# A change to a kernel

A Trainium2 kernel in raw Bass. Each change is traced through the code before it is run; then its result is given, and at the end why.

## The inputs

From the reference program:

~~~python
kernel_name = 'mk_gnn_resnorm_d4_gnn_r8_03eb74'
~~~

The reference program's inputs, by name, type and shape:

~~~text
x: float32 [1250, 1024]
src: int32 [21250]
dst: int32 [21250]
edge_type_8: int32 [21250]
L0_gnn_W: float32 [1024, 1024]
L0_gnn_b: float32 [1024]
L1_gnn_W_self0: float32 [1024, 1024]
L1_gnn_W_neigh0: float32 [1024, 1024]
L1_gnn_b0: float32 [1024]
L1_gnn_W_self1: float32 [1024, 1024]
L1_gnn_W_neigh1: float32 [1024, 1024]
L1_gnn_b1: float32 [1024]
L2_gnn_rms_w: float32 [1024]
L2_gnn_W_down: float32 [1024, 256]
L2_gnn_Wl: float32 [256, 256]
L2_gnn_Wr: float32 [256, 256]
L2_gnn_att: float32 [4, 64]
L2_gnn_W_up: float32 [256, 1024]
L3_gnn_weight: float32 [8, 1024, 1024]
L3_gnn_root: float32 [1024, 1024]
L3_gnn_bias: float32 [1024]
L3_gnn_w_gate: float32 [2048, 1024]
L3_gnn_b_gate: float32 [1024]
~~~

## The kernel

This version passes the check below. Parts that the changes do not touch are left out, as marked.

~~~python
from contextlib import ExitStack
import concourse.bass as bass
from concourse import mybir
F32 = mybir.dt.float32
F32R = mybir.dt.float32r
F16 = mybir.dt.float16
I32 = mybir.dt.int32
U16 = mybir.dt.uint16
ALU = mybir.AluOpType
ACT = mybir.ActivationFunctionType
AX = mybir.AxisListType
N = 1250
D = 1024
NT = 10
EP = 128
ET = 167
E_LAST = 41
NREL = 8
ROWS = [128] * 9 + [98]
CH = [(0, 418), (418, 416), (834, 416)]
TPAD = 1280
# ... lines 22 to 28 left out
NX, NL, NZ, NB, NPT, LAG = 4, 4, 10, 3, 11, 5
NG, LAST_B = 3, (ET - 1) // NB
# ... lines 31 to 51 left out
NPAD = TILES * 128
# ... lines 53 to 66 left out
class Signal:
    counted = False
    def __init__(self, h, step=1):
        self.h, self.step, self.n, self.at, self.total = h, step, 0, {}, 0
    def tick(self, *key):
        self.n += self.step
        self.at[key] = self.n
        return self.h, self.step
    def __call__(self, *key):
        return self.h, self.at[key] if Signal.counted else self.at.get(key, 0)
    def now(self):
        return self.h, self.n
class Banks:
# ... lines 80 to 90 left out
    def empty(self, *key):
        return self.out[self.former[key]] if Signal.counted else self.out[None]
    def at(self, *key):
        return self.tiles[self.of.get(key, 0)]
    def taken_out(self, signal, *key):
        h, step = signal.tick("bank", *key)
        self.out[key] = signal.now()
        return h, step
# ... lines 99 to 101 left out
    def wait_ge(self, h, v):
        if v > self.seen.get(h, 0):
            self.seen[h] = v
            self.e.wait_ge(h, v)
# ... lines 106 to 119 left out
def program(nc, x, xt, src, dst, ety, w0, b0, ws0, wn0, bb0, ws1, wn1, bb1, rmsw, wdown, wl, wr, att, wup, wupt,
            wslab, wroot, bias, wgx, wgu, bgate, out):
    ctx = ExitStack()
    with ctx:
        def at(name, shape, dt, kb):
            return nc.alloc_sbuf_tensor_at(name, shape, dt, offset=BASE + int(kb * KB))
        def dram(name, shape, dt=F32):
            return nc.dram_tensor(name, shape, dt, kind="Internal").ap()
        T0 = [dram(f"T0_{i}", (TPAD, N), U16) for i in range(3)]
# ... lines 129 to 135 left out
        EM = dram("EM", (TPAD, N * 4))
# ... lines 137 to 145 left out
        signals = []
        def steps(name):
            s = Signal(ctx.enter_context(nc.semaphore(name)))
            signals.append(s)
            return s
        def landed(name):
            s = Signal(ctx.enter_context(nc.semaphore(name)), 16)
            signals.append(s)
            return s
        P, V, A, G = steps("tensor_done"), steps("vector_done"), steps("scalar_done"), steps("gpsimd_done")
        edges, types, t0_fill0, b_in = landed("edges"), landed("types"), landed("t0_fill0"), landed("b_in")
        paced = [landed(f"paced{i}") for i in range(2)]
        em_fill, t0_add = landed("em_fill"), [landed(f"t0_add{i}") for i in range(3)]
        ct_out, pt_fill, gi_out = landed("ct_out"), landed("pt_fill"), landed("gi_out")
        ct_in, pt_put, cg_in = ([landed(f"{n}{i}") for i in range(2)] for n in ("ct_in", "pt_put", "cg_in"))
        recs_in, oh_out = landed("recs_in"), [landed(f"oh_out{i}") for i in range(2)]
        oh_in, rows_y = [landed(f"oh_in{i}") for i in range(NOH)], [landed(f"rows_y{i}") for i in range(NGB)]
        slab_in, bd_out = [landed(f"slab_in{i}") for i in range(NSLAB // 3)], landed("bd_out")
        x_in, x1_out = [landed(f"x_in{i}") for i in range(NX)], [landed(f"x1_out{i}") for i in range(NX)]
        w_in, t_out = [landed(f"w_in{i}") for i in range(2)], [landed(f"t_out{i}") for i in range(5)]
        t_in, h_in = [landed(f"t_in{i}") for i in range(5)], [landed(f"h_in{i}") for i in range(NL)]
        z_in, x2_out = [landed(f"z_in{i}") for i in range(NZ)], [landed(f"x2_out{i}") for i in range(NZ)]
        rf_in, vf_out = [landed(f"rf_in{i}") for i in range(6)], [landed(f"vf_out{i}") for i in range(3)]
        up_in = landed("up_in")
        ww_in = [[landed(f"ww_in{layer}{i}") for i in range(2)] for layer in range(2)]
        wd_in, wlr_in, xl_out, ed_out = landed("wd_in"), landed("wlr_in"), landed("xl_out"), landed("ed_out")
        slab_w, u_out = [landed(f"slab_w{i}") for i in range(6)], [landed(f"u_out{i}") for i in range(NU)]
        u_in, v_in = [landed(f"u_in{i}") for i in range(NUB)], [landed(f"v_in{i}") for i in range(2)]
        y_out, x3_out = [landed(f"y_out{i}") for i in range(NYB)], [landed(f"x3_out{i}") for i in range(2)]
        rows_in, em_put = [landed(f"rows_in{i}") for i in range(NG)], landed("em_put")
        dg_in = landed("dg_in")
        em_in = [landed(f"em_in{i}") for i in range(3)]
        wu_in, x2_in, bg_in = landed("wu_in"), landed("x2_in"), landed("bg_in")
        sx_in = landed("sx_in")
        late_in, zx_out = [landed(f"late_in{i}") for i in range(NLW)], [landed(f"zx_out{i}") for i in range(NZX)]
        xr_in = [landed(f"xr_in{i}") for i in range(3)]
        zx_in, out_put = [landed(f"zx_in{i}") for i in range(3)], [landed(f"out_put{i}") for i in range(3)]
        pairs = [ctx.enter_context(nc.psum_tensor(f"ps{i}", [128, 1024], F32)) for i in range(4)]
        psum = Banks([pairs[i // 2][:, 512 * (i % 2):512 * (i % 2) + 512] for i in range(8)], P.h)
        ident = at("ident", [128, 128], F32, 0)
        lmask = at("lmask", [128, 128], F32, 0.5)
        zero_w = at("zero_w", [128, N], F32, 200.46875)
        zero_c = zero_w[:, 0:N // 2].bitcast(U16)
        bc = at("bc", [128, D], F32, 3)
        ei = at("ei", [EP, 3, ET], I32, 7)
        cnt = at("cnt", [EP, 2, ET], F32, 9)
        times = at("times", [EP, ET], U16, 16.4375)
        adr = at("adr", [EP, 2, ET], I32, 10.375)
        cg = at("cg", [EP, ET], F32, 9)
        dg = at("dg", [128, NT], F32, 17.96875)
        ef = at("ef", [EP, 3, ET], F32, 11.75)
        key = at("key", [EP, 2, ET], F32, 13.75)
        dup = at("dup", [EP, 2, ET], F32, 15.125)
        tt = [at(f"tt{i}", [128, 256], F32, 11.75 + i) for i in range(5)]
        trash_i = at("trash_i", [128, 2], I32, 17.5)
        trash = at("trash", [128, 2], F32, 17.53125)
        onesf = at("onesf", [128, 2], F32, 17.59375)
        rw = at("rw", [128, 8], F32, 17.625)
        brel = at("brel", [128, 8], F32, 17.65625)
        bg = at("bg", [128, 8], F32, 17.6875)
        ident16 = at("ident16", [128, 128], F16, 17.71875)
        deg = at("deg", [128, 10], F32, 17.96875)
        dis = at("dis", [128, 10], F32, 18.03125)
        dinv = at("dinv", [128, 10], F32, 18.09375)
        rms = at("rms", [128, 10], F32, 18.15625)
        t10 = at("t10", [128, 10], F32, 18.21875)
# ... lines 212 to 234 left out
        own = at("own", [128, 4], F32, 2.84375)
# ... lines 236 to 257 left out
        dgp = at("dgp", [128, NT, 4], F32, O + 143.75)
# ... lines 259 to 309 left out
        gl = [at(f"gl{i}", [EP, NB, 256], F32, O + 129 + NB * i) for i in range(NG)]
        gr = [at(f"gr{i}", [EP, NB, 256], F32, O + 139 + NB * i) for i in range(NG)]
        ee = at("ee", [EP, ET, 4], F32, O + 184.5)
# ... lines 313 to 344 left out
        on = [at(f"on{i}", [128, D], F32, O + 136 + 4 * i) for i in range(3)]
# ... lines 346 to 356 left out
        def tensor(pe):
# ... lines 358 to 367 left out
            def equal_keys(n, ts, room=5):
# ... lines 369 to 372 left out
                for m, t in enumerate(ts):
                    o = ps[0:EP, EP * m:EP * m + EP]
                    pe.matmul(o, ends16[:, 1, t:t + 1].broadcast_to([EP, EP]), nodes16[0:EP, 0:EP], start=True, stop=False)
                    i = pe.matmul(o, ends16[:, 0, t:t + 1].broadcast_to([EP, EP]), ident16[0:EP, 0:EP], start=False, stop=True)
                i.then_inc(*P.tick("eq", n, ts[0]))
            def degrees(c):
                if c == 0:
                    psum.take("degs", b=4)
                    w.wait_ge(*psum.empty("degs"))
                w.wait_ge(*V("oh", c))
                for m, t in enumerate(ONE_HOT[c]):
                    r = EP if c == 0 else EP - 1
                    i = pe.matmul(psum.at("degs")[0:32, 0:40], ohb[0:r, m, :], oha[0:r, m, :], start=(t == 0),
                                  stop=(t == ET - 1))
                i.then_inc(*P.tick("degs", c))
# ... lines 388 to 408 left out
                for m in range(2):
                    c = slice(128 * m, 128 * m + 128)
                    if k == 0:
                        ps = psum.take("fold", g, m, b=5 + (2 * g + m) % 3)
                        w.wait_ge(*psum.empty("fold", g, m))
                    ps, t = psum.at("fold", g, m), sf[q % 6]
                    pe.matmul(ps[:, :], ups[:, 0, k, c], t[:, 0, :], start=(k == 0), stop=False)
                    pe.matmul(ps[:, :], ups[:, 0, k, c], t[:, 1, :], start=False, stop=False)
                    i = pe.matmul(ps[:, :], ups[:, 1, k, c], t[:, 0, :], start=False, stop=(k == 7))
                    if k == 7:
                        i.then_inc(*P.tick("fold", g, m))
                    elif m == 1:
                        i.then_inc(*P.tick("sf", q))
                if k == 7:
                    P.at["sf", q] = P.n
            for groups in DUP0[:SPANS_FIRST]:
                for ts, _ in groups:
                    equal_keys(0, ts)
            ps = psum.take("wmean", n=5)
            w.wait_ge(*up_in("up"))
            w.wait_ge(*psum.empty("wmean"))
            sum_of(ps[:, 0:256], [(onesf[:, 0:1].broadcast_to([128, 128]), upt[:, k, :]) for k in range(8)]).then_inc(*P.tick("wmean"))
            for n in range(20):
                project(n)
                if n < 3:
                    for ts, _ in DUP0[SPANS_FIRST + n]:
                        equal_keys(0, ts)
                if 3 <= n < 15:
                    counts(n - 3)
                if 15 <= n < 19:
                    degrees(n - 15)
                if n == 19:
                    ps = psum.take("dega", b=4)
                    w.wait_ge(*V("dct"))
                    w.wait_ge(*psum.empty("dega"))
                    pe.matmul(ps[:, 0:40], spread[:, :], dct[:, :], start=True, stop=True).then_inc(*P.tick("dega"))
                for q in FOLD[n]:
                    fold(q)
            def turn_rows(stage, i, tile):
                r = ROWS[i]
                for h in range(2):
                    ps = psum.take(stage, i, h)
                    w.wait_ge(*psum.empty(stage, i, h))
                    turn(ps, [(ps[:, 128 * m:128 * m + r], tile[0:r, 512 * h + 128 * m:512 * h + 128 * m + 128],
                               ident[0:r, 0:r]) for m in range(4)]).then_inc(*P.tick(stage, i, h))
            def first_layer(i, j, k):
                r = ROWS[i]
                ps = psum.at("z", i, j)
                for q, y in enumerate((yhi, ylo)):
                    ins = pe.matmul(ps[0:r, :], bp[0:ROWS[k], k, 128 * i:128 * i + r],
                                    y[0:ROWS[k], k, 512 * j:512 * j + 512], start=(k == 0 and q == 0),
                                    stop=(k == NT - 1 and q == 1))
                if k == NT - 1:
                    ins.then_inc(*P.tick("z", i, j))
            for i in range(4):
                for j in range(2):
                    psum.take("z", i, j)
            for k in range(NT):
                w.wait_ge(*V("bp", k))
                for i in range(4):
                    for j in range(2):
# ... lines 470 to 478 left out
            def spread_weights(layer):
# ... lines 480 to 482 left out
                pe.matmul(ps[:, 0:2], wl_[0:2, layer, 2:3].broadcast_to([2, 128]), ident[0:2, 0:2], start=True, stop=True).then_inc(
# ... lines 484 to 519 left out
            for layer in range(2):
                for q in range(4):
# ... lines 522 to 540 left out
                    if layer == 0 and q == 1:
# ... lines 542 to 544 left out
                        pe.matmul(ps[:, 0:NBR], smx[0:NBR, NREL:].broadcast_to([NBR, 128]), ident[0:NBR, 0:NBR], start=True,
                                  stop=True).then_inc(*P.tick("bsc"))
                    if layer == 0 and q == 1:
# ... lines 548 to 551 left out
                        pe.matmul(ps[:, 16:16 + NT], onesf[:, 0:1].broadcast_to([128, 128]), rtot[:, :], start=True,
# ... lines 553 to 562 left out
                    if layer == 1 and q == 2:
# ... lines 564 to 566 left out
                        pe.matmul(ps[:, 0:1], wdm[0:1, 1:2].broadcast_to([1, 128]), ident[0:1, 0:1], start=True,
# ... lines 568 to 712 left out
            pe.matmul(ps[:, 0:3], smx[0:3, NREL:].broadcast_to([3, 128]), ident[0:3, 0:3], start=True,
# ... lines 714 to 767 left out
        def rsqrt(dve, w, y, v, t, *key):
            w.wait_ge(*A("sqrt", *key))
            dve.reciprocal(y, y).then_inc(*V.tick())
            w.wait_ge(*V.now())
            dve.tensor_tensor(t, v, y, ALU.mult).then_inc(*V.tick())
            w.wait_ge(*V.now())
            dve.tensor_tensor(t, t, y, ALU.mult).then_inc(*V.tick())
            w.wait_ge(*V.now())
            dve.tensor_scalar(out=t, in0=t, scalar1=-0.5, scalar2=1.5, op0=ALU.mult, op1=ALU.add).then_inc(*V.tick())
            w.wait_ge(*V.now())
            dve.tensor_tensor(y, y, t, ALU.mult).then_inc(*V.tick("rsqrt", *key))
        def rstd(dve, w, stage, i0, i1):
# ... lines 780 to 782 left out
            rsqrt(dve, w, rsd[:, i0:i1], vpe[:, i0:i1], nmr[:, i0:i1], stage, i0)
# ... lines 784 to 789 left out
        def vector(dve):
# ... lines 791 to 838 left out
            def low_fold(q):
# ... lines 840 to 842 left out
                dve.tensor_reduce(out=wmx[:, q:q + 1], in_=rf[q % 6][:, :], axis=AX.X, op=ALU.max,
# ... lines 844 to 866 left out
            def cell_hot(c):
# ... lines 868 to 876 left out
                for to, v, width in ((cell_a, key, 128), (cell_b, cnt, 80)):
                    dve.tensor_tensor(to[:, 0:n, :], v[:, 1, t0:t0 + n, None].broadcast_to([EP, n, width]),
                                      wide[:, None, 0:width].broadcast_to([EP, n, width]), ALU.is_equal).then_inc(
# ... lines 880 to 886 left out
            def sources():
                dve.tensor_reduce(out=own[:, :], in_=ident[:, :].rearrange("p (m b) -> p m b", m=4), axis=AX.X,
                                  op=ALU.add).then_inc(*V.tick())
                dve.tensor_copy(spread[:, :].rearrange("p (m b) -> p m b", m=4),
                                ident[0:32, None, 0:32].broadcast_to([32, 4, 32])).then_inc(*V.tick())
# ... lines 892 to 904 left out
            def one_hot(c):
                t0, n = ONE_HOT[c][0], len(ONE_HOT[c])
                if c > 0:
                    w.wait_ge(*P("degs", c - 1))
                w.wait_ge(*V.now())
                for to, m, width in ((oha, 1, 40), (ohb, 0, 32)):
                    dve.tensor_tensor(to[:, 0:n, :], sab[:, m, t0:t0 + n, None].broadcast_to([EP, n, width]),
                                      step[:, None, 0:width].broadcast_to([EP, n, width]), ALU.is_equal).then_inc(
                        *V.tick("oh", c))
            def largest_piece(layer, j):
                w.wait_ge(*ww_in[layer][j % 2](j))
                dve.tensor_reduce(out=wm[layer][:, j:j + 1], in_=ww_[layer][j % 2][:, :, :], axis=AX.XY, op=ALU.max,
                                  apply_absolute_value=True).then_inc(*V.tick("wm", layer, j))
            def largest_of(layer):
                w.wait_ge(*V.now())
                dve.tensor_reduce(out=wl_[:, layer, 0:2], in_=wm[layer][:, :].rearrange("p (n j) -> p n j", n=2), axis=AX.X,
# ... lines 921 to 932 left out
            dve.tensor_tensor(upt[:, :, :], upt[:, :, :], wmean[:, None, :].broadcast_to([128, 8, 256]),
                              ALU.subtract).then_inc(*V.tick("upt"))
            cells()
            def low_y(i):
                r = ROWS[i]
                for j in range(2):
                    c = slice(512 * j, 512 * j + 512)
                    w.wait_ge(*A("yhi", i, j))
                    dve.scalar_tensor_tensor(out=ylo[0:r, i, c], in0=yraw[0:r, i, c], scalar=dis[0:r, i:i + 1],
# ... lines 942 to 947 left out
            def whole_slab(k):
                r, s0, s2 = ROWS[k], slab[3 * k % NSLAB], slab[(3 * k + 2) % NSLAB]
                w.wait_ge(*V("slab1", k))
                if k == 1:
                    w.wait_ge(*P("fold", 2 * NFR - 1, 1))
                if k == 4:
                    for f in vf_out:
                        w.wait_ge(*f("last"))
                if k == 8:
                    w.wait_ge(*ct_out("ct"))
                dve.scalar_tensor_tensor(out=bp[0:r, k, :], in0=s0[0:r, :], scalar=1.0, in1=s2[0:r, :], op0=ALU.mult,
                                         op1=ALU.add, accum_out=dinv[0:r, k:k + 1]).then_inc(*V.tick("slab02", k))
                w.wait_ge(*V.now())
                blk = bp[0:r, k, 128 * k:128 * k + r]
                dve.tensor_tensor(blk, blk.bitcast(F32), ident[0:r, 0:r], ALU.add).then_inc(*V.tick("bp", k))
            for n in range(20):
                if n == 1:
                    w.wait_ge(*A("ups"))
                    dve.tensor_tensor(ups[:, 1, :, :], upt[:, :, :], ups[:, 0, :, :].bitcast(F32), ALU.subtract).then_inc(
                        *V.tick("ups"))
                for q in FOLD[n]:
                    low_fold(q)
                if n == 17:
                    w.wait_ge(*V.now())
                    dve.tensor_reduce(out=smx[:, 0:NBR], in_=wmx[:, :].rearrange("p (r q) -> p r q", r=NBR), axis=AX.X,
                                      op=ALU.max).then_inc(*V.tick("wmx"))
                    w.wait_ge(*V.now())
                    largest_of(0)
                if n == 18:
                    add_slabs(0)
                if n == 19:
                    whole_slab(0)
                project(n)
                if n < 3:
                    for ts, columns in DUP0[SPANS_FIRST + n]:
                        equal_keys(0, ts, columns)
                if 2 <= n < 10:
                    for j in (2 * n - 4, 2 * n - 3):
                        largest_piece(0, j)
                if 2 <= n < 14:
                    cell_hot(n - 2)
                if n == 15:
                    one_over_counts()
                if n == 10:
                    sources()
                if 14 <= n < 18:
                    one_hot(n - 14)
                if n == 18:
                    w.wait_ge(*P("degs", 3))
                    dve.tensor_copy(dct[:, :], psum.at("degs")[0:32, 0:40]).then_inc(*psum.taken_out(V, "degs"))
                    V.at["dct",] = V.n
            w.wait_ge(*P("dega"))
            dve.tensor_tensor(dgp[:, :, :], psum.at("dega")[:, 0:40].rearrange("p (i m) -> p i m", m=4),
                              own[:, None, :].broadcast_to([128, NT, 4]), ALU.mult).then_inc(*psum.taken_out(V, "dega"))
            w.wait_ge(*V.now())
            dve.tensor_reduce(out=deg[:, :], in_=dgp[:, :, :], axis=AX.X, op=ALU.add).then_inc(*V.tick())
            w.wait_ge(*V.now())
            dve.tensor_scalar(out=deg[:, :], in0=deg[:, :], scalar1=1.0, scalar2=None, op0=ALU.add).then_inc(*V.tick("deg"))
            rsqrt(dve, w, dis[:, :], deg[:, :], t10[:, :], "dis")
            w.wait_ge(*V("rsqrt", "dis"))
            for k in range(NT):
                if k > 0:
                    add_slabs(k)
                    whole_slab(k)
                low_y(k)
            w.wait_ge(*V("bp", 9))
            dve.tensor_scalar(out=dinv[:, 0:9], in0=dinv[:, 0:9], scalar1=1.0, scalar2=None, op0=ALU.max).then_inc(*V.tick())
            dve.tensor_scalar(out=dinv[0:98, 9:10], in0=dinv[0:98, 9:10], scalar1=1.0, scalar2=None,
                              op0=ALU.max).then_inc(*V.tick())
            w.wait_ge(*V.now())
            dve.reciprocal(dinv[:, 0:9], dinv[:, 0:9]).then_inc(*V.tick())
            dve.reciprocal(dinv[0:98, 9:10], dinv[0:98, 9:10]).then_inc(*V.tick("dinv"))
            def turned_rows(stage, i):
                r = ROWS[i]
                for h in range(2):
                    pv = four(psum.at(stage, i, h), r)
                    s = (slice(None), slice(4 * h, 4 * h + 4), slice(128 * i, 128 * i + r))
                    w.wait_ge(*A(stage, i, h))
                    t = psum.taken_out(V, stage, i, h)
                    V.at[stage, i] = V.n
                    if stage in ("x2T", "x3T"):
                        to = (x16 if stage == "x2T" else x3t)
                        f, c = slice(4 * h, 4 * h + 4), slice(128 * i, 128 * i + r)
                        dve.scalar_tensor_tensor(out=to[:, f, 1, c], in0=pv, scalar=XS, in1=to[:, f, 0, c], op0=ALU.mult,
                                                 op1=ALU.subtract).then_inc(*t)
                    else:
                        dve.scalar_tensor_tensor(out=xl16[s], in0=pv, scalar=XS if stage == "xT" else ssc[:, 1, 2:3],
                                                 in1=xh16[s], op0=ALU.mult, op1=ALU.subtract).then_inc(*t)
            def largest_over_rows(layer):
                w.wait_ge(*P("wl", layer))
                dve.tensor_reduce(out=wl_[0:2, layer, 2:3], in_=psum.at("wl", layer)[0:2, 0:128], axis=AX.X, op=ALU.max).then_inc(
# ... lines 1039 to 1072 left out
            for i in range(NT):
                r, a = ROWS[i], i % NX
                w.wait_ge(*x_in[a](i))
                for j in range(2):
                    c = slice(512 * j, 512 * j + 512)
                    w.wait_ge(*P("z", i, j))
                    dve.scalar_tensor_tensor(out=zt[a][0:r, c], in0=psum.at("z", i, j)[0:r, :], scalar=dis[0:r, i:i + 1],
# ... lines 1080 to 1139 left out
            def edge_places(q, i):
# ... lines 1141 to 1159 left out
                elif (q, i) == (0, 3):
                    dve.tensor_tensor(member[:, :, :], e_bkt[:, None, :].broadcast_to([EP, NT, ET]),
                                      step[:, 0:NT, None].broadcast_to([EP, NT, ET]), ALU.is_equal).then_inc(*V.tick())
# ... lines 1163 to 1196 left out
                elif (q, i) == (1, 1):
                    w.wait_ge(*V.now())
                    dve.tensor_tensor(rank[:, :, :], rank[:, :, :], offs[:, :, None].broadcast_to([EP, NT, ET]), ALU.add).then_inc(
# ... lines 1200 to 1203 left out
                elif (q, i) == (1, 3):
                    w.wait_ge(*V.now())
                    dve.tensor_reduce(out=e_pos[:, :], in_=rank[:, :, :].rearrange("p i t -> p t i"), axis=AX.X, op=ALU.add).then_inc(
# ... lines 1207 to 1216 left out
                elif (q, i) == (1, 5):
                    dve.tensor_tensor(past[:, :, :], step[0:1, 0:GROUPS, None].broadcast_to([1, GROUPS, NT]),
                                      gend[0:1, None, :].broadcast_to([1, GROUPS, NT]), ALU.is_ge).then_inc(*V.tick())
                    w.wait_ge(*V.now())
                    dve.tensor_reduce(out=tile_f[:, :], in_=past[:, :, :], axis=AX.X, op=ALU.add).then_inc(*V.tick())
# ... lines 1222 to 1224 left out
                elif (q, i) == (2, 2):
                    for a in ct_in:
                        w.wait_ge(*a("last"))
# ... lines 1228 to 1256 left out
            for s in x1_out:
                w.wait_ge(*s("last"))
            w.wait_ge(*bd_out("bd"))
            for layer in range(2):
# ... lines 1261 to 1265 left out
                for q in range(4):
# ... lines 1267 to 1283 left out
                    if layer == 0 and q == 0:
                        w.wait_ge(*P("bmx"))
                        dve.tensor_reduce(out=smx[0:NBR, NREL:], in_=psum.at("bmx")[0:NBR, 0:128], axis=AX.X, op=ALU.max).then_inc(
# ... lines 1287 to 1301 left out
                    for i in range(NT):
                        if layer == 0:
# ... lines 1304 to 1309 left out
                            if (q, i) == (1, 9):
                                w.wait_ge(*b_in("bb0"))
                                dve.tensor_reduce(out=wl_[:, 0, 3:4], in_=bc[:, :], axis=AX.X, op=ALU.max,
                                                  apply_absolute_value=True).then_inc(*V.tick())
                        else:
                            finish_outer(q, i)
                            if (q, i) == (0, 0):
                                w.wait_ge(*wd_in("wd"))
                                dve.tensor_tensor(wd[:, :, :], wd[:, :, :], rw[:, :, None].broadcast_to([128, 8, 256]),
                                                  ALU.mult).then_inc(*V.tick())
                            if (q, i) == (0, 2):
                                w.wait_ge(*V.now())
                                dve.tensor_reduce(out=wdm[:, 0:1], in_=wd[:, :, :], axis=AX.XY, op=ALU.max,
                                                  apply_absolute_value=True).then_inc(*V.tick("wdm"))
                            if (q, i) == (1, 0):
                                w.wait_ge(*P("wdm"))
                                dve.tensor_reduce(out=wdm[0:1, 1:2], in_=psum.at("wdm")[0:1, 0:128], axis=AX.X, op=ALU.max).then_inc(
# ... lines 1327 to 1347 left out
            dve.tensor_tensor(t10[:, :], rsd[:, :], rsd[:, :], ALU.mult).then_inc(*V.tick())
            w.wait_ge(*V.now())
            dve.tensor_tensor(t10[:, :], t10[:, :], mvb[:, :, 1], ALU.mult).then_inc(*V.tick())
            w.wait_ge(*V.now())
            dve.tensor_scalar(out=vpe[:, :], in0=t10[:, :], scalar1=RMS_EPS, scalar2=None, op0=ALU.add).then_inc(*V.tick("rmsv"))
            w.wait_ge(*V.now())
            w.wait_ge(*em_fill("em"))
            for i in range(NT):
                turned_rows("x2T", i)
                if i == 5:
                    rsqrt(dve, w, rms[:, :], vpe[:, :], t10[:, :], "rms")
            w.wait_ge(*V.now())
            w.wait_ge(*P("x2T", 9, 1))
            for s in x2_out:
                w.wait_ge(*s("last"))
# ... lines 1363 to 1382 left out
            for s in (*t_out, *t_in):
                w.wait_ge(*s("last"))
# ... lines 1385 to 1387 left out
            for i0, i1 in ((0, 5), (5, 9), (9, 10)):
# ... lines 1389 to 1398 left out
                dve.tensor_tensor(zz_, zz_, atb[0:r, None, :].broadcast_to([r, m, 256]), ALU.mult).then_inc(*V.tick())
                w.wait_ge(*V.now())
                dve.tensor_reduce(out=ed[0:r, i0:i1, :].rearrange("p m h -> p (m h)"),
                                  in_=zz_.rearrange("p m (h d) -> p (m h) d", h=4), axis=AX.X, op=ALU.add).then_inc(*V.tick())
# ... lines 1403 to 1407 left out
                dve.tensor_tensor(ed[0:r, i0:i1, :], ed[0:r, i0:i1, :], dg[0:r, i0:i1, None].broadcast_to([r, m, 4]),
                                  ALU.add).then_inc(*t)
            for a in cg_in:
                w.wait_ge(*a("last"))
            dve.tensor_scalar(out=cg[:, :], in0=cg[:, :], scalar1=1.0, scalar2=None, op0=ALU.max).then_inc(*V.tick("cg"))
            for s in (*t_out, *t_in):
                w.wait_ge(*s("last"))
# ... lines 1415 to 1417 left out
            dve.tensor_reduce(out=yscale[:, 0:1], in_=sbw[:, 1, :], axis=AX.X, op=ALU.max).then_inc(*V.tick())
            def largest(j):
                w.wait_ge(*sx_in(j))
                dve.tensor_reduce(out=wmx2[:, j:j + 1], in_=sx[:, :], axis=AX.X, op=ALU.max,
# ... lines 1422 to 1425 left out
            for b, t0 in enumerate(range(0, ET, NB)):
                a, m = b % NG, min(NB, ET - t0)
                left, right, to = gl[a], gr[a], ee[:, t0:t0 + m, :].rearrange("p m h -> p (m h)")
                w.wait_ge(*rows_in[a](b))
# ... lines 1430 to 1439 left out
                dve.tensor_reduce(out=to, in_=left[:, 0:m, :].rearrange("p m (h d) -> p (m h) d", h=4), axis=AX.X,
# ... lines 1441 to 1443 left out
                dve.tensor_tensor(ee[:, t0:t0 + m, :], ee[:, t0:t0 + m, :], cg[:, t0:t0 + m, None].broadcast_to([EP, m, 4]),
                                  ALU.add).then_inc(*V.tick("ee", b))
# ... lines 1446 to 1451 left out
            dve.tensor_reduce(out=smx[:, 0:3], in_=wmx2[:, :].rearrange("p (r q) -> p r q", q=16), axis=AX.X,
                              op=ALU.max).then_inc(*V.tick("smx"))
            V.at["s8",] = V.n
            def maxima0(h):
                r = ROWS[0]
                w.wait_ge(*em_in[0](0))
                dve.tensor_reduce(out=mx[0:r, 0, h:h + 1], in_=eb[0][0:r, :, h], axis=AX.X, op=ALU.max,
                                  negate=True).then_inc(*V.tick("mx", 0, h))
            def maxima(i, part):
# ... lines 1461 to 1469 left out
                else:
# ... lines 1471 to 1477 left out
                    dve.tensor_reduce(out=mx[0:r, a, :], in_=m3[0:r, :, :].rearrange("p s h -> p h s"), axis=AX.X, op=ALU.max,
                                      negate=True).then_inc(*t)
            def normalise(i):
# ... lines 1481 to 1489 left out
                dve.tensor_tensor(gn[0:r, i, :].rearrange("p (h d) -> p h d", h=4), pv[:, :, 0:64],
                                  rd[0:r, a, :, None].broadcast_to([r, 4, 64]), ALU.mult).then_inc(*t)
            for s in (xl_out, ed_out):
                w.wait_ge(*s("last"))
# ... lines 1494 to 1524 left out
            for s in em_in:
                w.wait_ge(*s("last"))
# ... lines 1527 to 1551 left out
            dve.tensor_reduce(out=smx[0:3, NREL:], in_=psum.at("smx")[0:3, 0:128], axis=AX.X, op=ALU.max).then_inc(
# ... lines 1553 to 1684 left out
        def scalar(act):
# ... lines 1686 to 1704 left out
                    act.dma_start(VD[g // 2, m, :, 512 * (g % 2):512 * (g % 2) + 512], vf[n % 3][:, :]).then_inc(*vf_out[n % 3].tick(n))
            w.wait_ge(*G("ei"))
            whole = ET * (EP - 1)
            act.dma_start(ei[0:EP - 1, 1, :], dst[0:whole].rearrange("(p t) -> p t", t=ET)).then_inc(*edges.tick())
            act.dma_start(ei[EP - 1:EP, 1, 0:E_LAST], dst[whole:whole + E_LAST].rearrange("(p t) -> p t", p=1)).then_inc(
                *edges.tick())
            act.dma_start(ei[0:EP - 1, 2, :], ety[0:whole].rearrange("(p t) -> p t", t=ET)).then_inc(*types.tick())
            act.dma_start(ei[EP - 1:EP, 2, 0:E_LAST], ety[whole:whole + E_LAST].rearrange("(p t) -> p t", p=1)).then_inc(
                *types.tick("types"))
            w.wait_ge(*paced[0]("t0", 1))
            act.dma_start(upt[:, :, :], wupt).then_inc(*up_in.tick("up"))
            for q in range(5):
                load_fold(q)
            w.wait_ge(*V("upt"))
            copy(ups[:, 0, :, :], upt[:, :, :], "ups")
            for q in range(16 * NFR):
                if q >= 6:
                    w.wait_ge(*P("sf", q - 6))
                w.wait_ge(*rf_in[q % 6](q))
                copy(sf[q % 6][:, 0, :], rf[q % 6][:, :], "rf", q)
                if q + 5 < 16 * NFR:
                    load_fold(q + 5)
                if q % 8 == 3 and q > 8:
                    put_fold(q // 8 - 1)
            put_fold(2 * NFR - 1)
            for f in vf_out:
                f.at["last",] = f.n
            root_of(dis[:, :], deg[:, :], V("deg"), "dis")
            w.wait_ge(*V("rsqrt", "dis"))
            for i in range(NT):
                r = ROWS[i]
                for j in range(2):
                    c = slice(512 * j, 512 * j + 512)
                    act.mul(yhi[0:r, i, c], yraw[0:r, i, c], dis[0:r, i:i + 1]).then_inc(*A.tick("yhi", i, j))
            def turned_rows(stage, i, split):
                r = ROWS[i]
                for h in range(2):
                    pv = four(psum.at(stage, i, h), r)
                    s = (slice(None), slice(4 * h, 4 * h + 4), slice(128 * i, 128 * i + r))
                    w.wait_ge(*P(stage, i, h))
                    if stage in ("x2T", "x3T"):
                        to = (x16 if stage == "x2T" else x3t)
                        act.mul(to[:, 4 * h:4 * h + 4, 0, 128 * i:128 * i + r], pv, XS).then_inc(*A.tick(stage, i, h))
                    elif split:
                        if stage == "hT":
                            w.wait_ge(*V("ssc", 1))
                        act.mul(xh16[s], pv, XS if stage == "xT" else ssc[:, 1, 2:3]).then_inc(*A.tick(stage, i, h))
                    else:
                        act.activation(xT[s], pv, ACT.Copy).then_inc(*psum.taken_out(A, stage, i, h))
                A.at[stage, i] = A.n
            for i in range(NT):
                r, a = ROWS[i], i % NX
                root_of(rsd[:, i:i + 1], vpe[:, i:i + 1], V("vpe", "rs1", i), "rs1", i)
                w.wait_ge(*V("rs1", i))
                act.activation(zt[a][0:r, :], zt[a][0:r, :], ACT.Identity, scale=rsd[0:r, i:i + 1],
                               bias=nmr[0:r, i:i + 1]).then_inc(*A.tick("x1", i))
                w.wait_ge(*A("x1", i))
                act.dma_start(X1[128 * i:128 * i + r, :], zt[a][0:r, :]).then_inc(*x1_out[a].tick(i))
                if i > 1:
                    turned_rows("xT", i - 2, False)
            turned_rows("xT", 8, True)
            for s in x1_out:
                s.at["last",] = s.n
# ... lines 1768 to 1806 left out
            def finish_inner(q, i):
                r, n = ROWS[i], NT * q + i
                a = n % 5
                w.wait_ge(*psum.out["so", 0, q, i] if Signal.counted else V.now())
# ... lines 1811 to 1830 left out
            def finish_outer(q, i):
                r, a = ROWS[i], (NT * q + i) % 5
                if q < 3:
                    w.wait_ge(*psum.out["so", 1, q, i] if Signal.counted else V.now())
# ... lines 1835 to 1844 left out
            for s in x1_out:
                w.wait_ge(*s("last"))
# ... lines 1847 to 1881 left out
            for s in t_out:
                s.at["last",] = s.n
# ... lines 1884 to 1900 left out
            for s in x2_out:
                s.at["last",] = s.n
# ... lines 1903 to 1917 left out
            for i in range(NT):
                r = ROWS[i]
                w.wait_ge(*psum.out["xlr", i] if Signal.counted else V.now())
                act.dma_start(XL[128 * i:128 * i + r, :].rearrange("p (h d) -> p h d", h=4), xlx[0:r, i, :, 0:64]).then_inc(
                    *xl_out.tick())
                act.dma_start(XR[128 * i:128 * i + r, :], xrn[0:r, i, :]).then_inc(*xl_out.tick("last"))
# ... lines 1924 to 1926 left out
            for i in range(NT):
                r, a0 = ROWS[i], 128 * i * (N + 1)
                w.wait_ge(*V("ed", i))
                act.dma_start(diag[a0:a0 + (r - 1) * (N + 1) + 1:N + 1, :], ed[0:r, i, :]).then_inc(*ed_out.tick("last"))
            w.wait_ge(*V("cg"))
            act.activation(cg[:, :], cg[:, :], ACT.Ln).then_inc(*A.tick("cg"))
            for s in t_out:
                w.wait_ge(*s("last"))
            for q in range(4, NS):
                high_slab(q)
            w.wait_ge(*xl_out("last"))
# ... lines 1938 to 1957 left out
            for g in range(BH):
                for m in range(NT):
# ... lines 1960 to 1963 left out
                    if (g, m) == (BH - 1, 4):
                        act.activation(t10[:, 0:1], onesf[:, 0:1], ACT.Exp).then_inc(*A.tick())
            for s in u_out:
                s.at["last",] = s.n
            A.at["s8",] = A.n
            w.wait_ge(*V("ee", LAST_B))
# ... lines 1970 to 2070 left out
            for s in y_out:
                s.at["last",] = s.n
# ... lines 2073 to 2094 left out
            for s in y_out:
                w.wait_ge(*s("last"))
# ... lines 2097 to 2108 left out
            for s in zx_out:
                s.at["last",] = s.n
# ... lines 2111 to 2136 left out
        def gpsimd(pool):
# ... lines 2138 to 2159 left out
            def add_counts(table, n, t, bound):
                flat = table.rearrange("a b -> (a b)").rearrange("(c d) -> c d", d=1)
                return pool.indirect_dma_start(
                    out=flat, out_offset=bass.IndirectOffsetOnAxis(ap=adr[:, n, t:t + 1], axis=0),
                    in_=times[:, t:t + 1], in_offset=None, bounds_check=bound, oob_is_err=True, compute_op=ALU.add)
            for t, n in enumerate(ORDER):
# ... lines 2166 to 2171 left out
                add_counts(T0[n], 0, t, TPAD * N - 1).then_inc(*t0_add[n].tick(t))
                if t == 3:
                    past_the_last(2, NREL, "types")
            for s in t0_add:
                s.at["last",] = s.n
            def share(t):
                if t >= 2:
                    w.wait_ge(*ct_in[t % 2](t - 2))
                pool.indirect_dma_start(
                    out=cnt[:, 1, t:t + 1], out_offset=None, in_=CT.rearrange("a b -> (a b)").rearrange("(c d) -> c d", d=1),
                    in_offset=bass.IndirectOffsetOnAxis(ap=adr[:, 1, t:t + 1], axis=0)).then_inc(*ct_in[t % 2].tick(t))
            def put_record(t):
                if t >= 2:
                    w.wait_ge(*pt_put[t % 2](t - 2))
                to, of = (place[:, t:t + 1], rec_i[:, t, :]) if t < SOON else (rest_i[:, t - SOON, 4:5], rest_i[:, t - SOON, 0:4])
                pool.indirect_dma_start(
                    out=PT, out_offset=bass.IndirectOffsetOnAxis(ap=to, axis=0), in_=of,
                    in_offset=None, bounds_check=NPAD - 1, oob_is_err=True).then_inc(*pt_put[t % 2].tick(t))
            def multiplicity(t):
                w.wait_ge(*bd_out("bd"))
                if t >= 2:
                    w.wait_ge(*cg_in[t % 2](t - 2))
                pool.indirect_dma_start(
                    out=cg[:, t:t + 1], out_offset=None, in_=BD.rearrange("a b -> (a b)").rearrange("(c d) -> c d", d=1),
                    in_offset=bass.IndirectOffsetOnAxis(ap=adr[:, 0, t:t + 1], axis=0)).then_inc(*cg_in[t % 2].tick(t))
            w.wait_ge(*ct_out("ct"))
            w.wait_ge(*V("cells"))
            for t in range(ET):
                share(t)
            for t in range(ET):
                multiplicity(t)
            w.wait_ge(*V("rec"))
            w.wait_ge(*pt_fill("pt"))
            for t in range(SOON):
                put_record(t)
            for a in pt_put:
                a.at["soon",] = a.n
            for a in (*ct_in, *cg_in):
                a.at["last",] = a.n
            def put_logits(t):
                w.wait_ge(*V("ee", t // NB))
                w.wait_ge(*ed_out("last"))
                w.wait_ge(*em_put.now())
                pool.indirect_dma_start(
                    out=diag, out_offset=bass.IndirectOffsetOnAxis(ap=adr[:, 0, t:t + 1], axis=0),
                    in_=ee[:, t, :], in_offset=None, bounds_check=TPAD * N - 1, oob_is_err=True).then_inc(*em_put.tick("last"))
            w.wait_ge(*xl_out("last"))
            for t in range(ET):
                a, m = (t // NB) % NG, t % NB
                if t // NB >= NG:
                    w.wait_ge(*V("ee", t // NB - NG))
                for to, table, row in ((gl, XL, 0), (gr, XR, 1)):
                    pool.indirect_dma_start(
                        out=to[a][:, m, :], out_offset=None, in_=table,
                        in_offset=bass.IndirectOffsetOnAxis(ap=ei[:, row, t:t + 1], axis=0)).then_inc(
                        *rows_in[a].tick(t // NB))
                if t >= LAG:
                    put_logits(t - LAG + (t == ET - 1))
                if t == ET - 2:
                    put_logits(t - LAG + 1)
            for t in range(ET - LAG + 1, ET):
                put_logits(t)
            for g, (i, h) in enumerate(heads):
                if h == 3:
                    r = ROWS[i]
                    w.wait_ge(*em_in[i % 3](i))
                    if g >= 6:
                        w.wait_ge(*P("pt", *heads[g - 6], 2))
                    pool.tensor_copy(pb[g % 6][0:r, :], eb[i % 3][0:r, :, h]).then_inc(*G.tick("apart", i, h))
                    if i == 0:
                        w.wait_ge(*V("rest"))
                    for t in range(SOON + 4 * i, min(SOON + 4 * i + 4, ET)):
                        put_record(t)
            for t in range(SOON + 4 * NT, ET):
                put_record(t)
            for a in pt_put:
                a.at["last",] = a.n
# ... lines 2249 to 2251 left out
            for a in pt_put:
                w.wait_ge(*a("last"))
# ... lines 2254 to 2268 left out
            for s in y_out:
                w.wait_ge(*s("last"))
            w.wait_ge(*P("y3", NBR - 1, 9, 1))
            for t in range(TILES):
# ... lines 2273 to 2275 left out
                pool.indirect_dma_start(
                    out=yg[a][:, :], out_offset=None, in_=YD, in_offset=bass.IndirectOffsetOnAxis(ap=recs_i[:, t, 0:1], axis=0),
                    bounds_check=NREL * N - 1, oob_is_err=False).then_inc(*rows_y[a].tick(t))
# ... lines 2279 to 2286 left out
        def sync(sp):
            w = Waits(sp)
            def fill(table, value, r0, r1):
                u = value.shape[1]
                n = (r1 - r0) // 128 * (table.shape[1] // u)
                return sp.dma_start(table[r0:r1, :].rearrange("(p a) (b f) -> p (a b) f", p=128, f=u),
                                    value[:, None, :].broadcast_to([128, n, u]), allow_slow_non_contiguous=False)
            def bias_rows(v):
                return sp.dma_start(bc[:, :], v.rearrange("(a n) -> a n", a=1).broadcast_to([128, D]))
# ... lines 2296 to 2301 left out
            fill(T0[0], zero_c, 0, TPAD).then_inc(*t0_fill0.tick("t0"))
            w.wait_ge(edges.h, edges.total)
            fill(T0[1], zero_c, 0, TPAD).then_inc(*paced[0].tick("t0", 1))
            fill(T0[2], zero_c, 0, TPAD).then_inc(*paced[1].tick("t0", 2))
# ... lines 2306 to 2333 left out
            for u in range(30):
                k, n = u // 3, u % 3
                w.wait_ge(*t0_add[n]("last"))
# ... lines 2337 to 2353 left out
            def load_loops():
                w.wait_ge(*V("rsqrt", "dis"))
# ... lines 2356 to 2412 left out
            for s in x1_out:
                w.wait_ge(*s("last"))
# ... lines 2415 to 2435 left out
            w.wait_ge(*psum.out["so", 0, 3, 9] if Signal.counted else V.now())
# ... lines 2437 to 2449 left out
            for s in t_in:
                s.at["last",] = s.n
# ... lines 2452 to 2454 left out
            sp.dma_start(atb[:, :], att.rearrange("h d -> (h d)").rearrange("(a n) -> a n", a=1).broadcast_to(
# ... lines 2456 to 2464 left out
                    sp.dma_start(sx[:, :], late[j // 8][j % 8]).then_inc(*sx_in.tick(j))
            for q in range(3):
                load_slab(q)
            w.wait_ge(*P("x2T", 5, 1))
            w.wait_ge(*x2_out[5](5))
            load_slab(3)
            load_slab(4)
            w.wait_ge(*P("x2T", 6, 1))
            w.wait_ge(*x2_out[6](6))
            load_slab(5)
            w.wait_ge(*P("xd", 2, 1))
            for s in x2_out:
                w.wait_ge(*s("last"))
            for s in t_out:
                w.wait_ge(*s("last"))
            load_piece(0)
            for b in range(LAST_B + 1):
                for q in range(6, 16 * NBR):
                    if SPLIT_SLAB[q - 6] == b:
                        load_slab(q)
                for j in PIECES[b]:
                    load_piece(j + 1)
            def load_logits(i):
                r, a = ROWS[i], i % 3
                if i >= 3:
                    w.wait_ge(*A("exp", i - 3, 3))
                sp.dma_start(eb[a][0:r, :, :], EM[128 * i:128 * i + r, :].rearrange("p (s h) -> p s h", h=4)).then_inc(
                    *em_in[a].tick(i))
            w.wait_ge(*V("ee", LAST_B))
            w.wait_ge(*em_put("last"))
            load_logits(0)
            w.wait_ge(*P("s8"))
            w.wait_ge(*V("s8"))
            w.wait_ge(*A("s8"))
            for s in (xl_out, ed_out, *u_out):
                w.wait_ge(*s("last"))
            for i in range(1, 3):
                load_logits(i)
            sp.dma_start(wu[:, :, :], wup.rearrange("(k p) n -> p k n", p=128)).then_inc(*wu_in.tick("wu"))
            for i in range(3, NT):
                load_logits(i)
            for s in em_in:
                s.at["last",] = s.n
            w.wait_ge(*A("exp", 7, 3))
            for i in (5, 6, 7, 8, 9, 0, 1, 2, 3, 4):
                if i == 9:
                    w.wait_ge(*A("exp", 8, 3))
                elif i == 0:
                    w.wait_ge(*A("exp", 9, 3))
                sp.dma_start(z3[i][0:ROWS[i], :], X2[128 * i:128 * i + ROWS[i], :]).then_inc(*x2_in.tick("x2"))
            w.wait_ge(*P("s9"))
            w.wait_ge(*V("s9"))
            w.wait_ge(*A("s9"))
            bias_rows(bias).then_inc(*b_in.tick("bias"))
            sp.dma_start(bgr[:, :], bgate.rearrange("(a n) -> a n", a=1).broadcast_to([128, D])).then_inc(*bg_in.tick("bgate"))
            def load_up(r):
                if r >= 2:
                    w.wait_ge(*P("y3", r - 2, 9, 1))
                sp.dma_start(vv[r % 2][:, 1, :, :].bitcast(F32), VD[r].rearrange("m p d -> p m d")).then_inc(*v_in[r % 2].tick(r))
# ... lines 2524 to 2536 left out
            def load_records():
                for a in pt_put:
                    w.wait_ge(*a("last"))
# ... lines 2540 to 2589 left out
            for s in zx_out:
                w.wait_ge(*s("last"))
# ... lines 2592 to 2601 left out
        def count_steps():
            Signal.counted = False
# ... lines 2604 to 2607 left out
            Signal.counted = True
# ... lines 2609 to 2630 left out
def kernel(**inputs):
# ... lines 2632 to 2636 left out
    for name in _INS:
# ... lines 2638 to 2640 left out
        if name == "x_t":
            a = np.concatenate([a[:, :, i:i + 128].reshape(128, -1) for i in range(0, N, 128)][::-1], axis=1)
# ... lines 2643 to 2658 left out
~~~

## The check

Each version is built for the chip and then run in the instruction-level simulator with its race detector on. The run must end, and the outputs must be finite and agree with the reference within bounds. A version can fail by a data race, a semaphore race, a deadlock, NaN or inf, wrong values, a read of memory that it has not written, or a refusal by the build. The simulator fills memory that was never written with NaN and refuses most reads of bytes that still belong to an earlier tile.

## Change 1, to the kernel above

~~~diff
--- before.py
+++ after.py
@@ -172,7 +172,7 @@
         slab_w, u_out = [landed(f"slab_w{i}") for i in range(6)], [landed(f"u_out{i}") for i in range(NU)]
         u_in, v_in = [landed(f"u_in{i}") for i in range(NUB)], [landed(f"v_in{i}") for i in range(2)]
         y_out, x3_out = [landed(f"y_out{i}") for i in range(NYB)], [landed(f"x3_out{i}") for i in range(2)]
-        rows_in, em_put = [landed(f"rows_in{i}") for i in range(NG)], landed("em_put")
+        rows_in, em_put = [landed(f"rows_in{i}") for i in range(NG)], [landed(f"em_put{i}") for i in range(2)]
         dg_in = landed("dg_in")
         em_in = [landed(f"em_in{i}") for i in range(3)]
         wu_in, x2_in, bg_in = landed("wu_in"), landed("x2_in"), landed("bg_in")
@@ -2211,10 +2211,10 @@
             def put_logits(t):
                 w.wait_ge(*V("ee", t // NB))
                 w.wait_ge(*ed_out("last"))
-                w.wait_ge(*em_put.now())
+                w.wait_ge(*em_put[t % 2].now())
                 pool.indirect_dma_start(
                     out=diag, out_offset=bass.IndirectOffsetOnAxis(ap=adr[:, 0, t:t + 1], axis=0),
-                    in_=ee[:, t, :], in_offset=None, bounds_check=TPAD * N - 1, oob_is_err=True).then_inc(*em_put.tick("last"))
+                    in_=ee[:, t, :], in_offset=None, bounds_check=TPAD * N - 1, oob_is_err=True).then_inc(*em_put[t % 2].tick("last"))
             w.wait_ge(*xl_out("last"))
             for t in range(ET):
                 a, m = (t // NB) % NG, t % NB
@@ -2491,7 +2491,8 @@
                 sp.dma_start(eb[a][0:r, :, :], EM[128 * i:128 * i + r, :].rearrange("p (s h) -> p s h", h=4)).then_inc(
                     *em_in[a].tick(i))
             w.wait_ge(*V("ee", LAST_B))
-            w.wait_ge(*em_put("last"))
+            for a in em_put:
+                w.wait_ge(*a("last"))
             load_logits(0)
             w.wait_ge(*P("s8"))
             w.wait_ge(*V("s8"))
~~~

### Trace

1. The hunks, in order.
 - Hunk 1 turns `em_put` from one DMA semaphore into a list of two.
 - Hunk 2 makes `put_logits(t)` wait on, and add 16 to, `em_put[t % 2]`. It touches the DRAM table `diag` (`[TPAD*N, 4]` by its indexing), indices `adr[:, 0, t]` and source `ee[:, t, :]`.
 - Hunk 3 makes sync wait for the "last" value of both before `load_logits(0)` reads `EM`.

2. Is the order of calls still 0, 1, 2, ...? ET = 167, LAG = 5. At t = 5 the call is put 0; at t = 6, put 1; at t = 100, put 95. At t = 165, `put_logits(t - LAG + (t == ET - 1))` gives 160 and the next `if` gives 161. At t = 166 it gives 162. The closing `range(ET - LAG + 1, ET)` gives 163 to 166. Each t comes once, in rising order.

3. Can the semaphores be met by mixed increments? Even puts number 84, so `em_put[0]` ends at 84 * 16 = 1344; odd puts number 83, ending at 1328. Put 4 waits for `em_put[0]` >= 32, when only puts 0 and 2 have ticked it. Each semaphore has at most one DMA in flight, since the wait covers everything ticked on it so far. The Trainium skill's DMA page warns about two in-flight DMAs sharing one semaphore; that situation does not arise.

4. Does the reader still see every put? `a.at["last"]` is overwritten at each tick, so after counting it holds 1344 and 1328, and `for a in em_put: w.wait_ge(*a("last"))` demands both. Later `load_logits` calls follow on the same sync queue. Neither wait depends on `EM` being loaded, so no cycle appears. Other uses of `em_put`, if any, are in lines left out.

5. Is the source ready? `w.wait_ge(*V("ee", t // NB))` still covers `ee[:, t, :]`, and `ed_out("last")` still orders the diagonal stores before all puts. `ee` columns are distinct per t. This side is closed.

6. What was the removed ordering? Formerly `em_put.now()` before put t meant that put t-1 had landed. Now put t waits only for t-2: put 1 waits for 0 on `em_put[1]`, so puts 0 and 1 fly together, likewise 95 with 96, and 165 with 166. Being issued by one Pool queue is no substitute: the Trainium skill's DMA page says two DMAs through the same engine are not ordered, and only the completion semaphore orders them.

7. Can adjacent columns name the same row of `diag`? Edge e sits at partition e // 167, column e % 167. `adr[:, 0, t]` is the same index that `add_counts` uses to sum `times` into T0, and `multiplicity` reads back a count per address. That machinery exists because edges repeat. `equal_keys` compares edges inside one column, across partitions; it therefore says nothing about a pair lying in two different columns. Such edges keep one shared address, whose count the accumulation gathers across columns. With 127 * 167 + 41 = 21250 edges over 1250 * 1250 cells, random pairs would give roughly 140 repeats, and some of those likely fall in adjacent columns.

8. Is there a steadier collision? Partition 127 holds only `E_LAST` = 41 edges, so columns 41 to 166 have a filler there. `ADR` bounds of `TPAD * N - 1` and tiles such as `trash_i` (`[128, 2]`, with no column dimension) point to spare rows for entries to be discarded. A per-partition spare address would be shared by puts 41 and 42, 42 and 43, and so on to 166. The lines forming `adr` for fillers are left out, so this is likely rather than shown.

9. Would equal data excuse it? True repeats have the same source, destination and count, hence the same `ee`, and spare rows reach no output. Values should hold, yet two unordered DRAM writes to one address remain. `put_record` also alternates two semaphores, but it scatters to `place`, built from rank plus offset, which suggests one slot per edge; it does not cover repeated addresses.

10. Weighing: counts, sources and the final reader close. The open place is puts t and t+1 writing the same `diag` row, through cross-column repeats or fillers, with no wait between them. The forecast is a data race on the DRAM table. The remaining doubt is whether the unseen address lines keep adjacent columns distinct.

Verdict before the run: it fails with a data race (chance of passing: 30 in 100).

### Result

The version failed with a data race.

~~~text
RaceCondition: Single-core race (core 0)
WRITE(EM) without proper synchronization with prior op WRITE(EM) that updates em_put0 to 64, but this WRITE only waited on em_put0 >= 48. Both are SDMA packets (numbered per (queue, engine) ring, over the whole run, in the order their producers registered them): prior is packet #643 on SWDGE queue 0 (qPoolDynamic) engine 5; current is packet #646 on SWDGE queue 0 (qPoolDynamic) engine 5: same ring (engine 5), but no packet from #643 up to (not including) #646 carries DMB or WB, and a bit on the later packet itself orders nothing before it. Remedy: DMB or WB on the earlier packet (or one betwee [cut]
Prior Instruction I-32477 :  PL DMACopy out=[dt.float32@EM_set:[[4, 1600000], [1, 4]]] in=[dt.float32@ee_254_set+24:[[668, 128], [1, 4]], dt.int32@adr_56_set+6:[[334, 128], [1, 1]], R[Pool_val_1599999_32475]] queue=qPoolDynamic mode=Copy oob_is_err=True cce_op=AluOpType.bypass single_packet=False ant_dge_precooked=False  update:S[em_put0]+=16
Current Instruction I-32487 :  PL DMACopy out=[dt.float32@EM_set:[[4, 1600000], [1, 4]]] in=[dt.float32@ee_254_set+28:[[668, 128], [1, 4]], dt.int32@adr_56_set+7:[[334, 128], [1, 1]], R[Pool_val_1599999_32485]] queue=qPoolDynamic mode=Copy oob_is_err=True cce_op=AluOpType.bypass single_packet=False ant_dge_precooked=False  update:S[em_put1]+=16
~~~

## Why change 1 failed

Another version passed the same check. Against the failing version (the hunks that bear on the fault; 4 others are left out):

~~~diff
--- before.py
+++ after.py
@@ -172,7 +172,7 @@
         slab_w, u_out = [landed(f"slab_w{i}") for i in range(6)], [landed(f"u_out{i}") for i in range(NU)]
         u_in, v_in = [landed(f"u_in{i}") for i in range(NUB)], [landed(f"v_in{i}") for i in range(2)]
         y_out, x3_out = [landed(f"y_out{i}") for i in range(NYB)], [landed(f"x3_out{i}") for i in range(2)]
-        rows_in, em_put = [landed(f"rows_in{i}") for i in range(NG)], [landed(f"em_put{i}") for i in range(2)]
+        rows_in, em_put = [landed(f"rows_in{i}") for i in range(NG)], landed("em_put")
         dg_in = landed("dg_in")
         em_in = [landed(f"em_in{i}") for i in range(3)]
         wu_in, x2_in, bg_in = landed("wu_in"), landed("x2_in"), landed("bg_in")
@@ -2211,10 +2216,10 @@
             def put_logits(t):
                 w.wait_ge(*V("ee", t // NB))
                 w.wait_ge(*ed_out("last"))
-                w.wait_ge(*em_put[t % 2].now())
+                w.wait_ge(*em_put.now())
                 pool.indirect_dma_start(
                     out=diag, out_offset=bass.IndirectOffsetOnAxis(ap=adr[:, 0, t:t + 1], axis=0),
-                    in_=ee[:, t, :], in_offset=None, bounds_check=TPAD * N - 1, oob_is_err=True).then_inc(*em_put[t % 2].tick("last"))
+                    in_=ee[:, t, :], in_offset=None, bounds_check=TPAD * N - 1, oob_is_err=True).then_inc(*em_put.tick("last"))
             w.wait_ge(*xl_out("last"))
             for t in range(ET):
                 a, m = (t // NB) % NG, t % NB
@@ -2491,8 +2496,7 @@
                 sp.dma_start(eb[a][0:r, :, :], EM[128 * i:128 * i + r, :].rearrange("p (s h) -> p s h", h=4)).then_inc(
                     *em_in[a].tick(i))
             w.wait_ge(*V("ee", LAST_B))
-            for a in em_put:
-                w.wait_ge(*a("last"))
+            w.wait_ge(*em_put("last"))
             load_logits(0)
             w.wait_ge(*P("s8"))
             w.wait_ge(*V("s8"))
~~~

`put_logits` now waits on `em_put[t % 2].now()`, so put t waits only for put t-2. Even puts raise `em_put0` by 16 each. The prior write, at `adr` offset +6 and raising `em_put0` to 64, is put 6; the current one, at +7, is put 7. Put 7's own wait is `em_put1` >= 48, which covers puts 1, 3 and 5. For `em_put0` the Pool queue had seen only the 48 that put 6 waited for. No wait up to put 7 asks for 64; put 8 is the first put to do so.

The message calls both WRITE(EM) on one ring with no barrier bit between them. Likely an edge in column 6 repeats in column 7, giving one `diag` row; the lines forming `adr` are left out.

The rule is the Trainium skill's: the same engine or queue does not order two DMAs, and the ordering that a kernel author has is the completion semaphore. The message agrees that sharing a ring did not order these two; the remedy it names is a barrier bit on a packet. The repair restores one `em_put`, so each put waits for the one before, as in the passing kernel; this cures the ordering.

Harm on a chip is unclear, not run. Repeats of one edge likely carry equal `ee`, so either order would leave the same bytes, but the address lines are not printed.

The trace in hindsight. The forecast was right. Step 6 decided it, with step 7 supplying the shared row. The counts hold: 84 even puts make 1344, 83 odd puts make 1328, and 127 * 167 + 41 is 21250.

Steps 7 and 8 rested on unseen `adr` lines. The reported pair, columns 6 and 7, lies below column 41, where partition 127 still holds real edges. That favours the repeats of step 7 over the fillers of step 8, whose races stay untested. The doubt in step 10, whether adjacent columns stay distinct, is answered by inference: the report falls on puts 6 and 7 and not on puts 0 and 1, which were just as unordered, so columns 6 and 7 likely share a row, though the message prints no row addresses. The passing version has neither overlap between puts.

To carry over. When a semaphore that serialises indirect scatters is split by parity, check whether two neighbouring scatters can name the same destination row, because each then waits only for the one two before it.
